# Splitting the feed-forward tail (hidden, SiLU, down projection, last norm) into halves and shifting them across stages and tiles

A Trainium2 kernel in raw Bass, reviewed for correctness before it was run.

## The reference

~~~python
import numpy as np
import jax
import jax.numpy as jnp
def _softmax(x, axis=-1):
    return jax.nn.softmax(x, axis=axis)
def _gelu(x):
    return jax.nn.gelu(x, approximate=True)
def _silu(x):
    return jax.nn.silu(x)
def _sigmoid(x):
    return jax.nn.sigmoid(x)
def _layernorm(x, axis=-1, eps=1e-05):
    m = jnp.mean(x, axis=axis, keepdims=True)
    v = jnp.var(x, axis=axis, keepdims=True)
    return (x - m) / jnp.sqrt(v + eps)
def _scatter_add(tgt, idx, src, axis=0):
    return tgt.at[idx].add(src)
def _segment_sum(src, seg, n):
    return jax.ops.segment_sum(src, seg, n)
kernel_name = 'mk_gnn_resnorm_d1_gnn_r8_9aa351'
def setup_inputs(seed: int=0):
    np.random.seed(seed)
    _w = jnp.asarray
    def _rec_inputs():
        import jax
        import jax.numpy as jnp
        _gk = jax.random.key(seed)
        x = -0.0003929 + 0.9999 * jax.random.normal(jax.random.fold_in(_gk, 1), (4096, 512), jnp.float32)
        src = jax.random.randint(jax.random.fold_in(_gk, 2), (131072,), 0, 4096, jnp.int32)
        dst = jnp.minimum((4096 * jax.random.uniform(jax.random.fold_in(_gk, 3), (131072,)) ** 2.0).astype(jnp.int32), 32767)
        _o = jnp.argsort(dst, stable=True)
        src = src[_o]
        dst = dst[_o]
        edge_attr_8 = -4.48278e-06 + 1.00019 * jax.random.normal(jax.random.fold_in(_gk, 12), (131072, 8), jnp.float32)
        return (x, src, dst, edge_attr_8)
    x, src, dst, edge_attr_8 = _rec_inputs()
    def _L0_gnn_setup():
        import jax, jax.numpy as jnp
        import numpy as np
        L, C, H, E = (4096, 512, 8, 131072)
        D = C // H
        HID = 1024
        EPS = 1e-05
        def _ln(x, g, b):
            mu = jnp.mean(x, axis=-1, keepdims=True)
            var = jnp.var(x, axis=-1, keepdims=True)
            return (x - mu) * jax.lax.rsqrt(var + EPS) * g + b
        def _sparse_attention(z, row, col, bias, Wq, bq, Wk, bk, Wv, bv, Wo, bo):
            q = (z @ Wq + bq).reshape(L, H, D)
            k = (z @ Wk + bk).reshape(L, H, D)
            v = (z @ Wv + bv).reshape(L, H, D)
            scale = 1.0 / jnp.sqrt(jnp.asarray(D, z.dtype))
            scores = jnp.einsum('ehd,ehd->eh', q[row], k[col]) * scale + bias
            m = jax.ops.segment_max(scores, row, num_segments=L)
            p = jnp.exp(scores - m[row])
            ssum = jax.ops.segment_sum(p, row, num_segments=L)
            alpha = p / ssum[row]
            out = jax.ops.segment_sum(alpha[:, :, None] * v[col], row, num_segments=L)
            return out.reshape(L, C) @ Wo + bo
        key = jax.random.key(seed)
        ks = jax.random.split(key, 12)
        s = 0.02
        inp = {'x': jax.random.normal(ks[0], (L, C), jnp.float32), 'row_index': jnp.sort(jax.random.randint(ks[1], (E,), 0, L)), 'col_index': jax.random.randint(ks[2], (E,), 0, L), 'att_bias': jax.random.normal(ks[3], (E, H), jnp.float32), 'Wq': jax.random.normal(ks[4], (C, C), jnp.float32) * s, 'bq': jnp.zeros((C,), jnp.float32), 'Wk': jax.random.normal(ks[5], (C, C), jnp.float32) * s, 'bk': jnp.zeros((C,), jnp.float32), 'Wv': jax.random.normal(ks[6], (C, C), jnp.float32) * s, 'bv': jnp.zeros((C,), jnp.float32), 'Wo': jax.random.normal(ks[7], (C, C), jnp.float32) * s, 'bo': jnp.zeros((C,), jnp.float32), 'ln1_g': jnp.ones((C,), jnp.float32), 'ln1_b': jnp.zeros((C,), jnp.float32), 'ln2_g': jnp.ones((C,), jnp.float32), 'ln2_b': jnp.zeros((C,), jnp.float32), 'W1': jax.random.normal(ks[8], (C, HID), jnp.float32) * s, 'b1': jnp.zeros((HID,), jnp.float32), 'W2': jax.random.normal(ks[9], (HID, C), jnp.float32) * s, 'b2': jnp.zeros((C,), jnp.float32)}
        return inp
    _L0_gnn_all = _L0_gnn_setup()
    _L0_gnn_in = {k: v for k, v in _L0_gnn_all.items() if k in ('Wq', 'bq', 'Wk', 'bk', 'Wv', 'bv', 'Wo', 'bo', 'ln1_g', 'ln1_b', 'ln2_g', 'ln2_b', 'W1', 'b1', 'W2', 'b2')}
    del _L0_gnn_all
    return {'x': x, 'src': src, 'dst': dst, 'edge_attr_8': edge_attr_8, 'L0_gnn_Wq': _L0_gnn_in['Wq'], 'L0_gnn_bq': _L0_gnn_in['bq'], 'L0_gnn_Wk': _L0_gnn_in['Wk'], 'L0_gnn_bk': _L0_gnn_in['bk'], 'L0_gnn_Wv': _L0_gnn_in['Wv'], 'L0_gnn_bv': _L0_gnn_in['bv'], 'L0_gnn_Wo': _L0_gnn_in['Wo'], 'L0_gnn_bo': _L0_gnn_in['bo'], 'L0_gnn_ln1_g': _L0_gnn_in['ln1_g'], 'L0_gnn_ln1_b': _L0_gnn_in['ln1_b'], 'L0_gnn_ln2_g': _L0_gnn_in['ln2_g'], 'L0_gnn_ln2_b': _L0_gnn_in['ln2_b'], 'L0_gnn_W1': _L0_gnn_in['W1'], 'L0_gnn_b1': _L0_gnn_in['b1'], 'L0_gnn_W2': _L0_gnn_in['W2'], 'L0_gnn_b2': _L0_gnn_in['b2']}
def reference(x, src, dst, edge_attr_8, L0_gnn_Wq, L0_gnn_bq, L0_gnn_Wk, L0_gnn_bk, L0_gnn_Wv, L0_gnn_bv, L0_gnn_Wo, L0_gnn_bo, L0_gnn_ln1_g, L0_gnn_ln1_b, L0_gnn_ln2_g, L0_gnn_ln2_b, L0_gnn_W1, L0_gnn_b1, L0_gnn_W2, L0_gnn_b2):
    import jax
    import jax.numpy as jnp
    def _L0_gnn_ref(x, att_bias, Wq, bq, Wk, bk, Wv, bv, Wo, bo, ln1_g, ln1_b, ln2_g, ln2_b, W1, b1, W2, b2, row_index, col_index):
        import jax, jax.numpy as jnp
        import numpy as np
        L, C, H, E = (4096, 512, 8, 131072)
        D = C // H
        HID = 1024
        EPS = 1e-05
        def _ln(x, g, b):
            mu = jnp.mean(x, axis=-1, keepdims=True)
            var = jnp.var(x, axis=-1, keepdims=True)
            return (x - mu) * jax.lax.rsqrt(var + EPS) * g + b
        def _sparse_attention(z, row, col, bias, Wq, bq, Wk, bk, Wv, bv, Wo, bo):
            q = (z @ Wq + bq).reshape(L, H, D)
            k = (z @ Wk + bk).reshape(L, H, D)
            v = (z @ Wv + bv).reshape(L, H, D)
            scale = 1.0 / jnp.sqrt(jnp.asarray(D, z.dtype))
            scores = jnp.einsum('ehd,ehd->eh', q[row], k[col]) * scale + bias
            m = jax.ops.segment_max(scores, row, num_segments=L)
            p = jnp.exp(scores - m[row])
            ssum = jax.ops.segment_sum(p, row, num_segments=L)
            alpha = p / ssum[row]
            out = jax.ops.segment_sum(alpha[:, :, None] * v[col], row, num_segments=L)
            return out.reshape(L, C) @ Wo + bo
        z = _ln(x, ln1_g, ln1_b)
        att = _sparse_attention(z, row_index, col_index, att_bias, Wq, bq, Wk, bk, Wv, bv, Wo, bo)
        x = x + att
        z = _ln(x, ln2_g, ln2_b)
        ff = jax.nn.silu(z @ W1 + b1) @ W2 + b2
        return x + ff
    x = _layernorm(x + _L0_gnn_ref(x, edge_attr_8, L0_gnn_Wq, L0_gnn_bq, L0_gnn_Wk, L0_gnn_bk, L0_gnn_Wv, L0_gnn_bv, L0_gnn_Wo, L0_gnn_bo, L0_gnn_ln1_g, L0_gnn_ln1_b, L0_gnn_ln2_g, L0_gnn_ln2_b, L0_gnn_W1, L0_gnn_b1, L0_gnn_W2, L0_gnn_b2, src, dst), axis=-1)
    return x
_drawn_inputs = setup_inputs
def setup_inputs(seed=0):
    import zlib
    import numpy as np
    out = dict(_drawn_inputs(seed))
    spreads = {'L0_gnn_bq': (0.0, 0.8),
     'L0_gnn_bk': (0.0, 2.0),
     'L0_gnn_bv': (0.0, 0.342),
     'L0_gnn_bo': (0.0, 0.1),
     'L0_gnn_ln1_g': (1.0, 0.6),
     'L0_gnn_ln1_b': (0.0, 0.8),
     'L0_gnn_ln2_g': (1.0, 0.6),
     'L0_gnn_ln2_b': (0.0, 0.8),
     'L0_gnn_b1': (0.0, 0.461),
     'L0_gnn_b2': (0.0, 0.1)}
    factors = {'L0_gnn_Wq': 8.0, 'L0_gnn_Wk': 8.0, 'edge_attr_8': 2.866}
    for name, (base, spread) in spreads.items():
        noise = np.random.default_rng([zlib.crc32(name.encode()), seed]).standard_normal(out[name].shape)
        drawn = base * np.exp(spread * noise) if base else spread * noise
        out[name] = jnp.asarray(drawn.astype(out[name].dtype))
    for name, factor in factors.items():
        out[name] = (out[name] * factor).astype(out[name].dtype)
    return out
~~~

## The kernel before

This version passed the check below.

Parts that the change does not touch are left out, as marked.

~~~python
from contextlib import ExitStack
import concourse.bass as bass
from concourse import mybir
F32 = mybir.dt.float32
BF16 = mybir.dt.bfloat16
I32 = mybir.dt.int32
ALU = mybir.AluOpType
ACT = mybir.ActivationFunctionType
AX = mybir.AxisListType
P = 128
HEADS = 8
GROUP = 8
SUB = GROUP // 2
STREAMS = 8
REC = 12
LO = 64
EPS = 1e-5
PAIRS = GROUP // 2
PEEL = 5
PAD_BIAS = -3.0e38
FLOOR = -1.0e38
TINY = 1.0e-30
RESET_AT = 400
NO_COL = 1 << 20
def layer_kernel(nc, x, src, dst, edge_bias, Wq, bq, Wk, bk, Wv, bv, Wo, bo, ln1_g, ln1_b,
                 ln2_g, ln2_b, W1, b1, W2, b2, out):
    L, C = x.shape
    E = src.shape[0]
    HID = W1.shape[1]
    D = C // HEADS
    NT = L // P
    KT = C // P
    HT = HID // P
    HI = L // LO
    COLS = E // P
    STEPS = COLS // STREAMS
    SPI = STEPS // NT
    TB = COLS // P
    RPP = L // P
    NBLK = E // GROUP + 2 * L
    SH = SUB * HEADS
    FOLD = P // SH
    PADN = 96
    SCALE = float(D) ** -0.5
    assert HT == 8 and FOLD == 4 and D % FOLD == 0 and NT > 1
    assert SPI % 2 == 0 and SPI * NT == STEPS and (NBLK * GROUP) % (P * PADN) == 0
    srcT = nc.dram_tensor("srcT", [COLS, P], F32, kind="Internal").ap()
    hiT = nc.dram_tensor("hiT", [COLS, P], F32, kind="Internal").ap()
    records = nc.dram_tensor("records", [NBLK * GROUP, REC], F32, kind="Internal").ap()
    row_info = nc.dram_tensor("row_info", [L, 4], F32, kind="Internal").ap()
    row_key = nc.dram_tensor("row_key", [L], F32, kind="Internal").ap()
    rows_ranked = nc.dram_tensor("rows_ranked", [L, 4], F32, kind="Internal").ap()
    n_groups = nc.dram_tensor("n_groups", [1, NT], I32, kind="Internal").ap()
    qx = nc.dram_tensor("qx", [L, 2 * C], F32, kind="Internal").ap()
    kv = nc.dram_tensor("kv", [L, 2 * C], F32, kind="Internal").ap()
    blocks = records.rearrange("(n g) r -> n (g r)", g=GROUP)
    with ExitStack() as ctx:
        def sb(name, shape, dt=F32):
            return ctx.enter_context(nc.sbuf_tensor(name, shape, dt))
        def sem(name):
            return ctx.enter_context(nc.semaphore(name))
        region_a = sb("region_a", [P, 2 * GROUP * 2 * C])
        KV = [region_a[:, h * GROUP * 2 * C:(h + 1) * GROUP * 2 * C].rearrange("p (s c) -> p s c", s=GROUP)
# ... lines 64 to 157 left out
        cols = [sb(f"cols{i}", [P, GROUP]) for i in range(2)]
        sc = [sb(f"sc{i}", [P, GROUP + 1, HEADS]) for i in range(2)]
        pr = [sb(f"pr{i}", [P, GROUP + 1, HEADS]) for i in range(2)]
        m_run = sb("m_run", [P, HEADS])
        m_new = sb("m_new", [P, HEADS])
# ... lines 163 to 165 left out
        bank = [ctx.enter_context(nc.psum_tensor(f"bank{i}", [P, 512], F32)) for i in range(8)]
# ... lines 167 to 170 left out
        scT_ps, sc_ps = bank[0][:, 0:2 * P], bank[4][:, 0:2 * SH]
        vT_ps, acc_ps = bank[1], bank[7]
        wo_ps = y_ps = bank[3]
        h_ps = bank[5:7]
        names = """kv00 kv01 kv02 kv03 kv10 kv11 kv12 kv13 rec_loaded src_loaded edges_loaded weights_loaded consts_a pad_ready
            table_cleared keys_ready turned turned_sb turned_out onehots_free onehots_ready hist_done prefix_in
            prefix_out info_ready info_out keys_loaded srcb0 srcb1 srcb_used hit_ready g_done sel_free oh1_ready
            counted1 table_ready pos_ready rec_ready scat0 scat1 x_loaded stats1 std1 z1_ready z1_turned z1_sb x_out
            qkv_done qkv_sb qkv_out rank_ready ranked ranked_loaded ng_ready ng_out phase1_dve phase1_act
            phase1_pe weights2 row_loaded row_used qx_loaded x_ready idx_set prods_ready scT_ready
            scT_sb_ready sc_summed sc_ready p_ready v_dve v_act y_taken summed vT_sb_ready acc_ready acc_taken
            att_ready att_turned
            att_sb wo_done z2_ready z2_turned z2_sb h_done0 h_done1 q_taken h_act h_ready y_done out_ready out_sent consts_c
            s_ready quiet restarted pool_held dve_held sp_held stats_end stats_mid std_end std_mid""".split()
        S = {n: sem(n) for n in names}
        SRCB = [S["srcb0"], S["srcb1"]]
        SCAT = [S["scat0"], S["scat1"]]
        DMA_COUNTS = [S[n] for n in ("kv00", "kv01", "kv02", "kv03", "kv10", "kv11", "kv12", "kv13", "rec_loaded")]
        H_DONE = [S["h_done0"], S["h_done1"]]
        KVS = [[S[f"kv{h}{pair}"] for pair in range(PAIRS)] for h in range(2)]
        block = ctx.enter_context(nc.Block())
        def load_count(eng, t):
            return eng.value_load(n_groups[0:1, bass.ds(t, 1)], min_val=1, max_val=NBLK)
        def next_count(eng, t, count):
            with eng.If(t < NT - 1):
                nxt = nc.s_assert_within(t + 1, 1, NT - 1, skip_runtime_bounds_check_because="the If has t < NT - 1")
                eng.reg_mov(count, load_count(eng, nxt))
        def tile_groups(eng, n, f, body, alone, reset=None):
            body(f, 0)
            for g in range(1, PEEL):
                with eng.If(n > g):
                    body((f + g) % 2, g)
                with eng.Else():
                    alone(g)
            assert PEEL % 2
            with eng.If(n > PEEL):
                with eng.Fori(PEEL // 2, n // 2) as i:
                    if reset:
                        reset()
                    body(1 - f, PEEL)
                    with eng.If(n > i * 2 + 2):
                        body(f, PEEL)
        def by_half(eng, groups, tile):
            with eng.If(eng.snap(groups) % 2 > 0):
                tile(1)
            with eng.Else():
                tile(0)
        @block.sync
        def _(sp):
# ... lines 220 to 238 left out
            for to, of in ((srcT, qx_row), (hiT, kv_row)):
                sp.dma_start(to.rearrange("(b c) e -> c b e", c=P),
                             of[:, 0:COLS].rearrange("p (b e) -> p b e", b=TB)).then_inc(S["turned_out"], 16)
            sp.wait_ge(S["info_ready"], 1)
            sp.dma_start(row_info.rearrange("(h l) w -> h (l w)", h=HI),
# ... lines 244 to 252 left out
            def load_chunks(st, b):
                sp.wait_ge(S["srcb_used"], st + 1)
                sp.dma_start(srcb[b], chunk[bass.ds(st, 1), :].broadcast_to([P, STREAMS * P])).then_inc(SRCB[b], 16)
                sp.dma_start(hib[b], chunk_hi[bass.ds(st, 1), :].broadcast_to([HI, STREAMS * P])).then_inc(SRCB[b], 16)
            sp.dma_start(x_in, x[0:P, :]).then_inc(S["x_loaded"], 16)
            for b in range(2):
                load_chunks(b, b)
            with sp.Fori(0, NT) as it:
                sp.wait_ge(S["x_loaded"], it * 16 + 16)
                sp.dma_start(qx[bass.ts(it, P), C:2 * C], x_in).then_inc(S["x_out"], 16)
                for j in range(2, SPI):
                    load_chunks(it * SPI + j, j % 2)
                with sp.If(it < NT - 1):
# ... lines 266 to 268 left out
                    sp.wait_ge(S["x_out"], it * 16 + 16)
                    sp.dma_start(x_in, x[bass.ts(nxt, P), :]).then_inc(S["x_loaded"], 16)
                    for b in range(2):
                        load_chunks(nxt * SPI + b, b)
                sp.wait_ge(S["qkv_sb"], it * 3 + 3)
                sp.sem_inc(S["sp_held"], 1)
                sp.dma_start(qx[bass.ts(it, P), 0:C], qx_row[:, 0:C]).then_inc(S["qkv_out"], 16)
                sp.dma_start(kv[bass.ts(it, P), :], kv_row).then_inc(S["qkv_out"], 16)
            sp.wait_ge(S["x_out"], 16 * NT)
            sp.wait_ge(S["phase1_pe"], 1)
# ... lines 279 to 288 left out
            with sp.Fori(0, NT) as t:
                sp.wait_ge(S["row_used"], t)
                sp.dma_start(row_w[:, :], rows_ranked[bass.ts(t, P), :]).then_inc(S["row_loaded"], 16)
        @block.gpsimd
        def _(pool):
# ... lines 294 to 301 left out
            pool.memset(pad_rec[:, :, HEADS + 1:REC], 0.0).then_inc(S["pad_ready"], 1)
            pool.memset(rec_w[0][:, :, HEADS + 1:REC], 0.0).then_inc(S["consts_c"], 1)
            pool.memset(rec_w[1][:, :, HEADS + 1:REC], 0.0).then_inc(S["consts_c"], 1)
            pool.memset(region_a[:, COLS * (HEADS + 6) + C:], 0.0).then_inc(S["consts_c"], 1)
            pool.wait_ge(S["consts_c"], 3)
            pool.wait_ge(S["table_cleared"], 16 * (NBLK * GROUP // (P * PADN)))
            with pool.Fori(0, NT) as it:
# ... lines 309 to 335 left out
            def load_records(h):
                pool.reg_add(n_rec, n_rec, 1)
                pool.indirect_dma_start(rec[h][:, :, :].rearrange("p s r -> p (s r)"), None, blocks,
                                        bass.IndirectOffsetOnAxis(ap=idx[h][:, 0:1], axis=0)).then_inc(S["rec_loaded"], 16)
            def add_biases():
                hold(S["qx_loaded"], pool.snap(n_tiles) * 16)
                hold(S["s_ready"], pool.snap(n_x))
                pool.reg_add(n_x, n_x, 1)
                pool.tensor_tensor(x_bo, row_qx[:, C:2 * C], bo_all[:, :], ALU.add)
                pool.tensor_tensor(x_b2, row_qx[:, C:2 * C], b2_all[:, :], ALU.add).then_inc(S["x_ready"], 1)
            def send():
                with pool.If(pool.snap(n_tiles) > 2):
                    hold(S["out_ready"], pool.snap(n_out) + 1)
                    pool.reg_add(n_out, n_out, 1)
                    pool.indirect_dma_start(out, bass.IndirectOffsetOnAxis(ap=out_idx[:, 0:1], axis=0),
                                            out_w, None).then_inc(S["out_sent"], 16)
            def gather(h):
                g = pool.snap(groups)
# ... lines 354 to 357 left out
                pool.tensor_copy(cols[h][:, :].bitcast(I32), rec[h][:, :, HEADS].bitcast(I32))
                pool.tensor_scalar(idx[1 - h][:, :], idx[h][:, :], 1.0, row_w[:, 2:3], ALU.add, ALU.min).then_inc(S["idx_set"], 1)
                pool.reg_add(n_idx, n_idx, 1)
                hold(S["idx_set"], k + 1)
# ... lines 362 to 384 left out
            with pool.Fori(0, NT) as t:
# ... lines 386 to 390 left out
                pool.indirect_dma_start(row_qx, None, qx,
                                        bass.IndirectOffsetOnAxis(ap=row_w[:, 0:1].bitcast(I32), axis=0)).then_inc(S["qx_loaded"], 16)
                def first_records(f):
                    k = pool.snap(n_idx)
# ... lines 395 to 416 left out
            for i in range(max(NT - 2, 0), NT):
                pool.wait_ge(S["out_ready"], i + 1)
                pool.indirect_dma_start(out, bass.IndirectOffsetOnAxis(ap=out_idx[:, 0:1], axis=0),
                                        out_w, None).then_inc(S["out_sent"], 16)
            hold(S["rec_loaded"], pool.snap(n_rec) * 16)
            pool.wait_ge(S["out_sent"], 16 * NT)
        @block.scalar
        def _(act):
            for i, to in enumerate((qx_row, kv_row)):
# ... lines 426 to 429 left out
                last.then_inc(S["turned_sb"], 1)
            act.wait_ge(S["consts_c"], 2)
            act.wait_ge(S["edges_loaded"], 32)
            act.wait_ge(S["weights_loaded"], 16 * 13)
            act.wait_ge(S["info_ready"], 1)
            with act.Fori(0, NT) as it:
# ... lines 436 to 440 left out
                def fill(j):
# ... lines 442 to 446 left out
                    act.copy(rec_w[j % 2][:, :, HEADS:HEADS + 1].rearrange("p s o -> p (s o)").bitcast(I32),
                             dst_i[:, bass.ds(st * STREAMS, STREAMS)]).then_inc(S["rec_ready"], 1)
                act.wait_ge(S["stats1"], it + 1)
                act.activation(std[:, :], mv[:, 1:2], ACT.Sqrt, bias=eps_t[:, :]).then_inc(S["std1"], 1)
# ... lines 451 to 461 left out
                for w, to in enumerate((qx_row[:, 0:C], kv_row[:, 0:C], kv_row[:, C:2 * C])):
                    act.wait_ge(S["qkv_done"], it * 3 + w + 1)
                    act.activation(to, qkv_ps[w][:, :], ACT.Copy, scale=SCALE if w == 0 else 1.0).then_inc(S["qkv_sb"], 1)
            act.drain()
            act.mul(b1_half[:, :], b1_col[:, :], 0.5).then_inc(S["phase1_act"], 1)
# ... lines 467 to 474 left out
            def take_scT():
                n = act.snap(n_scT)
                act.wait_ge(S["scT_ready"], n + 1)
                act.copy(scT_sb, scT_ps).then_inc(S["scT_sb_ready"], 1)
                act.reg_add(n_scT, n_scT, 1)
            def take_vT():
                n = act.snap(n_vT)
                act.wait_ge(S["summed"], n * PAIRS + 3 * PAIRS)
                act.wait_ge(S["acc_ready"], n)
                act.copy(vT_sb, vT_ps[:, :]).then_inc(S["vT_sb_ready"], 1)
                act.reg_add(n_vT, n_vT, 1)
            def turn_att(k):
                act.wait_ge(S["att_turned"], k)
                act.copy(attT, turn_ps[:, :]).then_inc(S["att_sb"], 1)
            def std_of(stats_sem, std_sem, k):
                act.wait_ge(stats_sem, k)
                act.activation(std[:, :], mv[:, 1:2], ACT.Sqrt, bias=eps_t[:, :]).then_inc(std_sem, 1)
            def turn_z2(k):
                act.wait_ge(S["z2_turned"], k)
                for c in range(KT):
                    last = act.activation(z2T[:, c * P:(c + 1) * P], turn_ps[:, c * P:(c + 1) * P], ACT.Identity,
                                          bias=ln2_cols[:, 1, c:c + 1], scale=ln2_cols[:, 0, c:c + 1])
                last.then_inc(S["z2_sb"], 1)
            def hidden(k, a):
                act.wait_ge(H_DONE[a], k)
                for c in range(a * HT // 2, (a + 1) * HT // 2):
                    ps = h_ps[c // 4][:, (c % 4) * P:(c % 4 + 1) * P]
                    act.activation(th[:, c * P:(c + 1) * P], ps, ACT.Tanh, bias=b1_half[:, c:c + 1], scale=0.5)
                    last = act.activation(hb[:, c * P:(c + 1) * P], ps, ACT.Identity, bias=b1_half[:, c:c + 1], scale=0.5)
                if a == 1:
                    last.then_inc(S["h_act"], 1)
            count = act.alloc_register("act_count")
            act.reg_mov(count, load_count(act, 0))
            with act.Fori(0, NT) as t:
                n = act.snap(count, min_val=1, max_val=NBLK)
                def norms(stage):
                    if stage == 0:
                        with act.If(t > 1):
                            act.reg_add(n_end, n_end, 1)
                            std_of(S["stats_end"], S["std_end"], act.snap(n_end))
                    if stage == 2:
                        with act.If(t > 0):
                            std_of(S["stats_mid"], S["std_mid"], t)
                def tail(stage):
                    if stage == 0:
                        with act.If(t > 0):
                            turn_att(t)
                    if stage == 2:
                        with act.If(t > 0):
                            turn_z2(t)
                    if stage == 3:
                        with act.If(t > 0):
                            hidden(t, 1)
                def middle(stage):
                    if stage == 1:
                        next_count(act, t, count)
                    if stage == 3:
                        with act.If(t > 0):
                            hidden(t, 0)
                def alone(stage):
                    norms(stage)
                    middle(stage)
                    tail(stage)
                def body(h, stage):
                    g = act.snap(groups)
                    take_scT()
                    if stage == 0:
                        with act.If(t > 0):
                            take_vT()
                    else:
                        take_vT()
                    norms(stage)
                    act.wait_ge(S["sc_ready"], g + 1)
                    act.activation(pr[h][:, :, :], sc[h][:, :, :], ACT.Exp).then_inc(S["p_ready"], 1)
                    act.drain()
                    for s in range(SUB, GROUP):
                        for hd in range(HEADS):
                            v = KV[h][:, s, C + hd * D:C + (hd + 1) * D]
                            last = act.activation(v, v, ACT.Copy, scale=pr[h][:, s, hd:hd + 1])
                        if s % 2:
                            last.then_inc(S["v_act"], 1)
                        if s == GROUP - 3:
                            middle(stage)
                    act.reg_add(groups, groups, 1)
                    tail(stage)
                by_half(act, groups, lambda f: tile_groups(act, n, f, body, alone))
            std_of(S["stats_end"], S["std_end"], NT - 1)
            take_vT()
# ... lines 563 to 565 left out
            for a in range(2):
                hidden(NT, a)
            std_of(S["stats_end"], S["std_end"], NT)
        @block.vector
        def _(dve):
# ... lines 571 to 647 left out
            with dve.Fori(0, NT) as it:
                def step(j):
# ... lines 650 to 664 left out
                    dve.wait_ge(S["g_done"], st + 1)
                    dve.tensor_tensor(sel, sel_ps[b][:, :], lo_oh[b][:, :, :].rearrange("p s l -> p (s l)"), ALU.mult).then_inc(S["sel_free"], 1)
                    dve.drain()
                    dve.tensor_reduce(base_w[:, :], sel.rearrange("p (s l) -> p s l", s=STREAMS), AX.X, ALU.add)
                    dve.drain()
                    dve.wait_ge(SCAT[b], (it * (SPI // 2) + j // 2) * 16 * STREAMS)
                    dve.tensor_tensor(pos_i[b][:, :], base_w[:, :], rank_w[:, :], ALU.add).then_inc(S["pos_ready"], 1)
                dve.wait_ge(S["x_loaded"], it * 16 + 16)
                dve.bn_stats(stats[:, :], x_in)
# ... lines 674 to 679 left out
                dve.wait_ge(S["z1_turned"], it)
                dve.tensor_scalar(z1, x_in, mv[:, 0:1], rstd[:, 0:1], ALU.subtract, ALU.mult).then_inc(S["z1_ready"], 1)
                step(1)
                dve.tensor_scalar(greater, keys_all, key_col[:, bass.ds(it, 1)], 0.0, ALU.is_gt, ALU.add,
# ... lines 684 to 712 left out
            def products(h):
# ... lines 714 to 716 left out
                for pair in range(PAIRS):
                    of = slice(2 * pair, 2 * pair + 2)
                    dve.wait_ge(KVS[h][pair], loaded)
                    dve.tensor_tensor(prods[:, of, :], KV[h][:, of, 0:C],
                                      q_w.unsqueeze(1).broadcast_to([P, 2, C]), ALU.mult).then_inc(S["prods_ready"], 1)
                dve.reg_add(n_prods, n_prods, 1)
                dve.reg_add(loads[h], loads[h], 1)
            def add_sum():
                n = dve.snap(n_acc)
                dve.wait_ge(S["acc_ready"], n + 1)
                dve.tensor_tensor(acc, acc, acc_ps[:, :], ALU.add).then_inc(S["acc_taken"], 1)
                dve.reg_add(n_acc, n_acc, 1)
            def add_weights(h):
                dve.tensor_reduce(l_sum[:, :], pr[h][:, 0:GROUP, :].rearrange("p s h -> p h s"), AX.X, ALU.add)
                dve.tensor_tensor(l_run[:, :], l_run[:, :], pr[h][:, GROUP, :], ALU.mult)
                dve.drain()
                dve.tensor_tensor(l_run[:, :], l_run[:, :], l_sum[:, :], ALU.add)
            def scale_acc(h):
                dve.tensor_tensor(heads(acc), heads(acc), pr[h][:, GROUP, :].unsqueeze(2).broadcast_to([P, HEADS, D]), ALU.mult)
                dve.drain()
            def statistics(ps, stats_sem):
# ... lines 738 to 740 left out
            def residual_stats(k):
                dve.wait_ge(S["x_ready"], k)
                dve.wait_ge(S["wo_done"], k)
                dve.tensor_tensor(z2, wo_ps[:, :], x_bo, ALU.add)
                dve.drain()
                statistics(z2, S["stats_mid"])
            def residual(k):
                dve.tensor_tensor(s_w, z2, x_b2, ALU.add).then_inc(S["s_ready"], 1)
                dve.wait_ge(S["std_mid"], k)
                dve.reciprocal(rstd[:, :], std[:, :])
                dve.drain()
                dve.tensor_scalar(z2, z2, mv[:, 0:1], rstd[:, 0:1], ALU.subtract, ALU.mult).then_inc(S["z2_ready"], 1)
            def silu(k):
                dve.wait_ge(S["h_act"], k)
                dve.scalar_tensor_tensor(hT, th, 1.0, hb, ALU.add, ALU.mult).then_inc(S["h_ready"], 1)
            def last_stats():
                dve.wait_ge(S["y_done"], dve.snap(n_out) + 1)
                dve.tensor_tensor(s_w, s_w, y_ps[:, :], ALU.add).then_inc(S["y_taken"], 1)
                dve.drain()
                statistics(s_w, S["stats_end"])
            def last_norm(column):
                dve.wait_ge(S["std_end"], dve.snap(n_out) + 1)
                dve.reciprocal(rstd[:, :], std[:, :])
                dve.drain()
                hold(S["out_sent"], dve.snap(n_out) * 16)
                dve.reg_add(n_out, n_out, 1)
                dve.tensor_copy(out_idx[:, :], perm[:, column].bitcast(I32))
                dve.tensor_scalar(out_w, s_w, mv[:, 0:1], rstd[:, 0:1], ALU.subtract, ALU.mult)
                dve.drain().then_inc(S["out_ready"], 1)
            def finish():
                add_sum()
# ... lines 772 to 775 left out
                dve.drain()
                dve.tensor_tensor(heads(att), heads(acc), l_inv[:, :].unsqueeze(2).broadcast_to([P, HEADS, D]), ALU.mult).then_inc(S["att_ready"], 1)
            count = dve.alloc_register("dve_count")
            dve.reg_mov(count, load_count(dve, 0))
            with dve.Fori(0, NT) as t:
                n = dve.snap(count, min_val=1, max_val=NBLK)
                dve.drain()
                hold(S["qx_loaded"], t * 16 + 16)
                dve.tensor_copy(q_w, row_qx[:, 0:C]).then_inc(S["q_taken"], 1)
                dve.drain()
                def gap(stage):
                    if stage == 3:
                        next_count(dve, t, count)
                    if stage == 0:
                        with dve.If(t > 1):
                            last_stats()
                    if stage == 1:
                        with dve.If(t > 1):
                            last_norm(bass.ds(t, 1))
                    if stage == 2:
                        with dve.If(t > 0):
                            residual_stats(t)
                    if stage == 4:
                        with dve.If(t > 0):
                            silu(t)
                def tail(stage):
                    if stage == 2:
                        with dve.If(t > 0):
                            residual(t)
                def alone(stage):
                    gap(stage)
                    tail(stage)
                def body(h, stage):
                    g = dve.snap(groups)
                    products(h)
                    if stage > 1:
                        add_sum()
                    if stage > 0:
                        dve.drain()
                        add_weights(1 - h)
                    gap(stage)
                    if stage == 0:
                        dve.memset(m_run[:, :], FLOOR)
                    s_all = sc[h][:, 0:GROUP, :]
                    dve.wait_ge(S["sc_summed"], g + 1)
                    dve.tensor_tensor(s_all, sc_ps.rearrange("p (s h) -> p s h", s=GROUP), bias_w[h][:, :, :], ALU.add)
                    dve.drain()
                    dve.tensor_reduce(m_new[:, :], s_all.rearrange("p s h -> p h s"), AX.X, ALU.max)
                    dve.drain()
                    dve.tensor_tensor(m_new[:, :], m_new[:, :], m_run[:, :], ALU.max)
                    dve.drain()
                    dve.tensor_tensor(s_all, s_all, m_new[:, :].unsqueeze(1).broadcast_to([P, GROUP, HEADS]), ALU.subtract)
                    dve.tensor_tensor(sc[h][:, GROUP, :], m_run[:, :], m_new[:, :], ALU.subtract).then_inc(S["sc_ready"], 1)
                    dve.drain()
                    dve.tensor_copy(m_run[:, :], m_new[:, :])
                    if stage > 0:
                        scale_acc(1 - h)
                    dve.wait_ge(S["p_ready"], g + 1)
                    for s0 in range(0, SUB, 2):
                        v = KV[h][:, s0:s0 + 2, C:2 * C].rearrange("p s (h d) -> p s h d", h=HEADS)
                        dve.tensor_tensor(v, v, pr[h][:, s0:s0 + 2, :].unsqueeze(3).broadcast_to([P, 2, HEADS, D]),
                                          ALU.mult).then_inc(S["v_dve"], 1)
                    tail(stage)
                    if stage == 0:
                        with dve.If(t > 0):
                            finish()
                        dve.drain()
                        dve.memset(l_run[:, :], 0.0)
                        dve.memset(acc, 0.0)
                    dve.reg_add(groups, groups, 1)
                by_half(dve, groups, lambda f: tile_groups(dve, n, f, body, alone, reset))
                with dve.If(n > 1):
                    add_sum()
                    dve.drain()
                def close(f):
                    add_weights(1 - f)
                    scale_acc(1 - f)
                dve.drain()
                by_half(dve, groups, close)
            last_stats()
            last_norm(slice(NT, NT + 1))
            finish()
            residual_stats(NT)
            residual(NT)
            silu(NT)
            last_stats()
            last_norm(slice(NT + 1, NT + 2))
        @block.tensor
        def _(pe):
            pe.wait_ge(S["keys_ready"], 1)
            for i, of in enumerate((src_f, hi_f)):
                for b in range(TB):
                    last = pe.transpose(bank[2 * i + b // 4][:, (b % 4) * P:(b % 4 + 1) * P], of[:, b * P:(b + 1) * P], ident[:, :])
                    if b % 4 == 3 or b == TB - 1:
                        last.then_inc(S["turned"], 1)
            pe.wait_ge(S["turned_sb"], 2)
            pe.matmul(count_ps, zeros_bf[:, 0:HI], zeros_bf[:, :], start=True, stop=True)
# ... lines 873 to 921 left out
                    project(j - 1)
                for w in range(SPI - 1, 3):
                    project(w)
            pe.wait_ge(S["qkv_done"], 3 * NT)
            pe.sem_inc(S["phase1_pe"], 1)
            pe.wait_ge(S["qkv_sb"], 3 * NT)
            pe.wait_ge(S["sel_free"], STEPS + 1)
            pe.wait_ge(S["weights2"], 48)
            pe.wait_ge(S["ng_out"], 16)
            groups = pe.alloc_register("pe_groups")
            n_scT = pe.alloc_register("pe_scT")
            n_acc = pe.alloc_register("pe_acc")
            for r in (groups, n_scT, n_acc):
                pe.reg_mov(r, 0)
            pe.sem_inc(S["summed"], 2 * PAIRS)
            pe.sem_inc(S["y_taken"], 1)
            prod_cols = prods.rearrange("p s (h j i) -> p i (s h) j", h=HEADS, j=FOLD)
            def sum_d(a):
                n = pe.snap(n_scT)
                pe.wait_ge(S["prods_ready"], n * PAIRS + (a + 1) * (PAIRS // 2))
                for i in range(D // FOLD):
                    last = pe.matmul(scT_ps[:, a * P:(a + 1) * P], prod_cols[:, i, a * SH:(a + 1) * SH], ident[:, :],
                                     start=i == 0, stop=i == D // FOLD - 1, is_transpose=True)
                if a == 1:
                    last.then_inc(S["scT_ready"], 1)
            def turn_scores():
                n = pe.snap(n_scT)
                pe.wait_ge(S["sc_ready"], n)
                pe.wait_ge(S["scT_sb_ready"], n + 1)
                for a in range(2):
                    last = pe.matmul(sc_ps[:, a * SH:(a + 1) * SH], scT_sb[:, a * P:(a + 1) * P], fold[:, :], start=True, stop=True)
                last.then_inc(S["sc_summed"], 1)
                pe.reg_add(n_scT, n_scT, 1)
            def turn_sum():
                n = pe.snap(n_acc)
                pe.wait_ge(S["vT_sb_ready"], n + 1)
                pe.wait_ge(S["acc_taken"], n)
# ... lines 959 to 979 left out
            def turn_att(k):
# ... lines 981 to 983 left out
                last.then_inc(S["att_turned"], 1)
            def out_proj(k, a):
                if a == 0:
                    pe.wait_ge(S["y_taken"], k)
                    pe.wait_ge(S["att_sb"], k)
                for c in range(a * KT // 2, (a + 1) * KT // 2):
                    last = pe.matmul(wo_ps[:, :], attT[:, c * P:(c + 1) * P], Wo_sb[:, c, :], start=c == 0, stop=c == KT - 1)
                if a == 1:
                    last.then_inc(S["wo_done"], 1)
            def turn_z2(k):
                pe.wait_ge(S["z2_ready"], k)
                for c in range(KT):
                    last = pe.transpose(turn_ps[:, c * P:(c + 1) * P], z2[:, c * P:(c + 1) * P], ident[:, :])
                last.then_inc(S["z2_turned"], 1)
            def up(k, a):
                if a == 0:
                    pe.wait_ge(S["z2_sb"], k)
                for m in range(a * HT // 2, (a + 1) * HT // 2):
                    for c in range(KT):
                        last = pe.matmul(h_ps[m // 4][:, (m % 4) * P:(m % 4 + 1) * P], W1_sb[:, c, m * P:(m + 1) * P],
                                         z2T[:, c * P:(c + 1) * P], start=c == 0, stop=c == KT - 1)
                last.then_inc(H_DONE[a], 1)
            def down(k, a):
                if a == 0:
                    pe.wait_ge(S["s_ready"], k)
                    pe.wait_ge(S["h_ready"], k)
                for m in range(a * HT // 2, (a + 1) * HT // 2):
                    last = pe.matmul(y_ps[:, :], hT[:, m * P:(m + 1) * P], W2_sb[:, m, :], start=m == 0, stop=m == HT - 1)
                if a == 1:
                    last.then_inc(S["y_done"], 1)
            def behind(k, stage, a):
                if stage in (0, 2):
                    if a == 1:
                        (turn_att if stage == 0 else turn_z2)(k)
                else:
                    {1: out_proj, 3: up, 4: down}[stage](k, a)
            count = pe.alloc_register("pe_count")
            pe.reg_mov(count, load_count(pe, 0))
            with pe.Fori(0, NT) as t:
                n = pe.snap(count, min_val=1, max_val=NBLK)
                def tail(stage, a):
                    if (stage, a) == (1, 1):
                        next_count(pe, t, count)
                    if stage < PEEL and (stage not in (0, 2) or a == 1):
                        with pe.If(t > 0):
                            behind(t, stage, a)
                def alone(stage):
                    for a in range(2):
                        tail(stage, a)
                def body(h, stage):
                    if stage == 0:
                        with pe.If(t > 0):
                            sum_v(1 - h, PAIRS - 2)
                    else:
                        sum_v(1 - h, PAIRS - 2)
                    sum_d(0)
                    sum_d(1)
                    if stage == 0:
                        with pe.If(t > 0):
                            last_pair(1 - h)
                    else:
                        last_pair(1 - h)
                    turn_scores()
                    tail(stage, 0)
                    if stage == 0:
                        with pe.If(t > 0):
                            turn_sum()
                    else:
                        turn_sum()
                    for pair in range(PAIRS // 2):
                        sum_v(h, pair)
                    tail(stage, 1)
                by_half(pe, n_scT, lambda f: tile_groups(pe, n, f, body, alone))
            def rest(h):
                sum_v(h, PAIRS - 2)
                last_pair(h)
            by_half(pe, groups, rest)
            turn_sum()
            for stage in range(PEEL):
                for a in range(2):
                    behind(NT, stage, a)
_INS = ["x", "src", "dst", "edge_attr_8"] + ["L0_gnn_" + n for n in (
    "Wq", "bq", "Wk", "bk", "Wv", "bv", "Wo", "bo", "ln1_g", "ln1_b", "ln2_g", "ln2_b", "W1", "b1", "W2", "b2")]
def kernel(**inputs):
    import numpy as _np
    import concourse.bacc as _bacc
    from concourse import mybir as _mybir
    from concourse.bass_utils import run_bass_kernel_spmd as _run
    nc = _bacc.Bacc("TRN2", target_bir_lowering=False, num_devices=1)
    arrays, args = {}, []
    for name in _INS:
        a = _np.ascontiguousarray(inputs[name])
        arrays[f"in_{name}_dram"] = a
        args.append(nc.dram_tensor(f"in_{name}_dram", a.shape, _mybir.dt.from_np(a.dtype), kind="ExternalInput").ap())
    shape = inputs["x"].shape
    args.append(nc.dram_tensor("out_0_dram", shape, _mybir.dt.float32, kind="ExternalOutput").ap())
# ... lines 1080 to 1083 left out
~~~

## The change

The change spreads the feed-forward work of the previous tile more evenly over the peeled stages. `hidden`, `silu` and `down` are handled in halves with a semaphore pair each, and the second half of `silu` and `down` moves to stage 0 of the next tile. The final statistics move to stage 1, with `last_norm` placed after the scores are handed over. On the Scalar engine the exponential is issued ahead of the copy of the summed values, so that the Vector engine gets its weights earlier.

~~~diff
--- before.py
+++ after.py
@@ -179,14 +179,15 @@
             qkv_done qkv_sb qkv_out rank_ready ranked ranked_loaded ng_ready ng_out phase1_dve phase1_act
             phase1_pe weights2 row_loaded row_used qx_loaded x_ready idx_set prods_ready scT_ready
             scT_sb_ready sc_summed sc_ready p_ready v_dve v_act y_taken summed vT_sb_ready acc_ready acc_taken
             att_ready att_turned
-            att_sb wo_done z2_ready z2_turned z2_sb h_done0 h_done1 q_taken h_act h_ready y_done out_ready out_sent consts_c
+            att_sb wo_done z2_ready z2_turned z2_sb h_done0 h_done1 h_act0 h_act1 h_ready0 h_ready1 q_taken y_done out_ready out_sent consts_c
             s_ready quiet restarted pool_held dve_held sp_held stats_end stats_mid std_end std_mid""".split()
         S = {n: sem(n) for n in names}
         SRCB = [S["srcb0"], S["srcb1"]]
         SCAT = [S["scat0"], S["scat1"]]
         DMA_COUNTS = [S[n] for n in ("kv00", "kv01", "kv02", "kv03", "kv10", "kv11", "kv12", "kv13", "rec_loaded")]
+        H_ACT, H_READY = [S["h_act0"], S["h_act1"]], [S["h_ready0"], S["h_ready1"]]
         H_DONE = [S["h_done0"], S["h_done1"]]
         KVS = [[S[f"kv{h}{pair}"] for pair in range(PAIRS)] for h in range(2)]
         block = ctx.enter_context(nc.Block())
         def load_count(eng, t):
@@ -500,16 +501,15 @@
                 for c in range(a * HT // 2, (a + 1) * HT // 2):
                     ps = h_ps[c // 4][:, (c % 4) * P:(c % 4 + 1) * P]
                     act.activation(th[:, c * P:(c + 1) * P], ps, ACT.Tanh, bias=b1_half[:, c:c + 1], scale=0.5)
                     last = act.activation(hb[:, c * P:(c + 1) * P], ps, ACT.Identity, bias=b1_half[:, c:c + 1], scale=0.5)
-                if a == 1:
-                    last.then_inc(S["h_act"], 1)
+                last.then_inc(H_ACT[a], 1)
             count = act.alloc_register("act_count")
             act.reg_mov(count, load_count(act, 0))
             with act.Fori(0, NT) as t:
                 n = act.snap(count, min_val=1, max_val=NBLK)
                 def norms(stage):
-                    if stage == 0:
+                    if stage == 1:
                         with act.If(t > 1):
                             act.reg_add(n_end, n_end, 1)
                             std_of(S["stats_end"], S["std_end"], act.snap(n_end))
                     if stage == 2:
@@ -521,32 +521,32 @@
                             turn_att(t)
                     if stage == 2:
                         with act.If(t > 0):
                             turn_z2(t)
-                    if stage == 3:
-                        with act.If(t > 0):
-                            hidden(t, 1)
                 def middle(stage):
                     if stage == 1:
                         next_count(act, t, count)
                     if stage == 3:
                         with act.If(t > 0):
                             hidden(t, 0)
+                    if stage == 4:
+                        with act.If(t > 0):
+                            hidden(t, 1)
                 def alone(stage):
                     norms(stage)
                     middle(stage)
                     tail(stage)
                 def body(h, stage):
                     g = act.snap(groups)
                     take_scT()
+                    norms(stage)
+                    act.wait_ge(S["sc_ready"], g + 1)
+                    act.activation(pr[h][:, :, :], sc[h][:, :, :], ACT.Exp).then_inc(S["p_ready"], 1)
                     if stage == 0:
                         with act.If(t > 0):
                             take_vT()
                     else:
                         take_vT()
-                    norms(stage)
-                    act.wait_ge(S["sc_ready"], g + 1)
-                    act.activation(pr[h][:, :, :], sc[h][:, :, :], ACT.Exp).then_inc(S["p_ready"], 1)
                     act.drain()
                     for s in range(SUB, GROUP):
                         for hd in range(HEADS):
                             v = KV[h][:, s, C + hd * D:C + (hd + 1) * D]
@@ -749,11 +749,12 @@
                 dve.wait_ge(S["std_mid"], k)
                 dve.reciprocal(rstd[:, :], std[:, :])
                 dve.drain()
                 dve.tensor_scalar(z2, z2, mv[:, 0:1], rstd[:, 0:1], ALU.subtract, ALU.mult).then_inc(S["z2_ready"], 1)
-            def silu(k):
-                dve.wait_ge(S["h_act"], k)
-                dve.scalar_tensor_tensor(hT, th, 1.0, hb, ALU.add, ALU.mult).then_inc(S["h_ready"], 1)
+            def silu(k, a):
+                of = slice(a * HID // 2, (a + 1) * HID // 2)
+                dve.wait_ge(H_ACT[a], k)
+                dve.scalar_tensor_tensor(hT[:, of], th[:, of], 1.0, hb[:, of], ALU.add, ALU.mult).then_inc(H_READY[a], 1)
             def last_stats():
                 dve.wait_ge(S["y_done"], dve.snap(n_out) + 1)
                 dve.tensor_tensor(s_w, s_w, y_ps[:, :], ALU.add).then_inc(S["y_taken"], 1)
                 dve.drain()
@@ -787,24 +788,29 @@
                     if stage == 3:
                         next_count(dve, t, count)
                     if stage == 0:
                         with dve.If(t > 1):
-                            last_stats()
+                            silu(dve.snap(n_out) + 1, 1)
                     if stage == 1:
                         with dve.If(t > 1):
-                            last_norm(bass.ds(t, 1))
+                            last_stats()
                     if stage == 2:
                         with dve.If(t > 0):
                             residual_stats(t)
                     if stage == 4:
                         with dve.If(t > 0):
-                            silu(t)
+                            silu(t, 0)
+                def late(stage):
+                    if stage == 1:
+                        with dve.If(t > 1):
+                            last_norm(bass.ds(t, 1))
                 def tail(stage):
                     if stage == 2:
                         with dve.If(t > 0):
                             residual(t)
                 def alone(stage):
                     gap(stage)
+                    late(stage)
                     tail(stage)
                 def body(h, stage):
                     g = dve.snap(groups)
                     products(h)
@@ -829,8 +835,9 @@
                     dve.drain()
                     dve.tensor_copy(m_run[:, :], m_new[:, :])
                     if stage > 0:
                         scale_acc(1 - h)
+                    late(stage)
                     dve.wait_ge(S["p_ready"], g + 1)
                     for s0 in range(0, SUB, 2):
                         v = KV[h][:, s0:s0 + 2, C:2 * C].rearrange("p s (h d) -> p s h d", h=HEADS)
                         dve.tensor_tensor(v, v, pr[h][:, s0:s0 + 2, :].unsqueeze(3).broadcast_to([P, 2, HEADS, D]),
@@ -851,14 +858,16 @@
                     add_weights(1 - f)
                     scale_acc(1 - f)
                 dve.drain()
                 by_half(dve, groups, close)
+            silu(NT - 1, 1)
             last_stats()
             last_norm(slice(NT, NT + 1))
             finish()
             residual_stats(NT)
             residual(NT)
-            silu(NT)
+            silu(NT, 0)
+            silu(NT, 1)
             last_stats()
             last_norm(slice(NT + 1, NT + 2))
         @block.tensor
         def _(pe):
@@ -930,9 +939,10 @@
             pe.wait_ge(S["ng_out"], 16)
             groups = pe.alloc_register("pe_groups")
             n_scT = pe.alloc_register("pe_scT")
             n_acc = pe.alloc_register("pe_acc")
-            for r in (groups, n_scT, n_acc):
+            n_down = pe.alloc_register("pe_down")
+            for r in (groups, n_scT, n_acc, n_down):
                 pe.reg_mov(r, 0)
             pe.sem_inc(S["summed"], 2 * PAIRS)
             pe.sem_inc(S["y_taken"], 1)
             prod_cols = prods.rearrange("p s (h j i) -> p i (s h) j", h=HEADS, j=FOLD)
@@ -1003,29 +1013,35 @@
                         last = pe.matmul(h_ps[m // 4][:, (m % 4) * P:(m % 4 + 1) * P], W1_sb[:, c, m * P:(m + 1) * P],
                                          z2T[:, c * P:(c + 1) * P], start=c == 0, stop=c == KT - 1)
                 last.then_inc(H_DONE[a], 1)
             def down(k, a):
+                pe.wait_ge(H_READY[a], k)
                 if a == 0:
                     pe.wait_ge(S["s_ready"], k)
-                    pe.wait_ge(S["h_ready"], k)
                 for m in range(a * HT // 2, (a + 1) * HT // 2):
                     last = pe.matmul(y_ps[:, :], hT[:, m * P:(m + 1) * P], W2_sb[:, m, :], start=m == 0, stop=m == HT - 1)
                 if a == 1:
                     last.then_inc(S["y_done"], 1)
             def behind(k, stage, a):
                 if stage in (0, 2):
                     if a == 1:
                         (turn_att if stage == 0 else turn_z2)(k)
-                else:
-                    {1: out_proj, 3: up, 4: down}[stage](k, a)
+                elif stage < 4:
+                    (out_proj if stage == 1 else up)(k, a)
+                elif a == 0:
+                    down(k, 0)
             count = pe.alloc_register("pe_count")
             pe.reg_mov(count, load_count(pe, 0))
             with pe.Fori(0, NT) as t:
                 n = pe.snap(count, min_val=1, max_val=NBLK)
                 def tail(stage, a):
                     if (stage, a) == (1, 1):
                         next_count(pe, t, count)
-                    if stage < PEEL and (stage not in (0, 2) or a == 1):
+                    if (stage, a) == (0, 0):
+                        with pe.If(t > 1):
+                            pe.reg_add(n_down, n_down, 1)
+                            down(pe.snap(n_down), 1)
+                    if stage < PEEL and (stage not in (0, 2) or a == 1) and (stage, a) != (4, 1):
                         with pe.If(t > 0):
                             behind(t, stage, a)
                 def alone(stage):
                     for a in range(2):
@@ -1058,11 +1074,13 @@
                 sum_v(h, PAIRS - 2)
                 last_pair(h)
             by_half(pe, groups, rest)
             turn_sum()
+            down(NT - 1, 1)
             for stage in range(PEEL):
                 for a in range(2):
                     behind(NT, stage, a)
+            down(NT, 1)
 _INS = ["x", "src", "dst", "edge_attr_8"] + ["L0_gnn_" + n for n in (
     "Wq", "bq", "Wk", "bk", "Wv", "bv", "Wo", "bo", "ln1_g", "ln1_b", "ln2_g", "ln2_b", "W1", "b1", "W2", "b2")]
 def kernel(**inputs):
     import numpy as _np
~~~

## The check

The check is the build for the chip, then a run in the instruction-level simulator with its race detector on. The run must end, and the outputs must be finite and agree with the reference within bounds. The ways it can end:

A. it passes
B. a data race: two accesses to the same memory (SBUF, PSUM or DRAM) that nothing orders, a PSUM bank conflict among them
C. a semaphore race: a wait that different increments can meet, or an increment or clear that is not ordered with a wait and can change what the wait sees
D. deadlock or hang: instructions wait on each other for ever, whether the build finds the cycle, the simulator stops, or the run times out
E. NaN or inf turns up in an output or on the way
F. wrong values: finite, but they differ from the reference by more than the check allows
G. a read of memory that was never written or still holds another tile's data, or an access out of bounds
H. the build refuses the kernel: no space, an operand or instruction that the hardware rules do not allow, or a check of the builder such as low-precision accumulation
I. the chip stops the program with an error

## The review, before the run

**Counts inside the loop**
- `silu(dve.snap(n_out) + 1, 1)` at stage 0 of trip t has n_out = t-2, so it handles tile t-1. `H_ACT[1]` reaches t-1 in ACT's `middle(4)` of the trip before. Safe.
- PE's `n_down` becomes 1 at t = 2, so `down(1, 1)` follows `down(1, 0)` from stage 4 of trip 1. Safe.
- `y_done` reaches t-1 at PE stage 0. `last_stats` waits for it in `gap(1)`, and ACT's `norms(1)` and DVE's `late(1)` follow. `out_proj(t, 0)` waits for `y_taken` = t, which `gap(1)` gives before DVE waits for `sc_summed`. No cycle.
- `alone` keeps the same order when a tile has fewer than five groups.

**Buffers**
- Bank 3 (`wo_ps = y_ps`) now holds an open accumulation from stage 4 to stage 0 of the next trip. In the tile loop and the epilogue, only `out_proj` and `down` write it, and `out_proj` waits for `y_taken`.
- `down(k, 0)` still waits for `s_ready`, so the read of `wo_ps` is over.
- `hT`, `th` and `hb` are used in disjoint halves. DVE rewrites `hT` only after `last_stats` has waited for `y_done`. ACT rewrites `th` and `hb` only behind `H_DONE`, which follows a later DVE `z2_ready`.
- Banks 5 and 6 are refilled after `z2_sb`, which ACT issues after both earlier `hidden` halves.
- `mv` and `std`: `std_end` is consumed in `late(1)` before `residual_stats` in `gap(2)`. Safe.
- Exp before `take_vT`: the write of `pr[h]` is ordered by `sc_ready`, behind DVE's earlier reads. The `act.drain()` still stands between Exp and its use as `scale`. PE's `turn_sum` in a body now needs that body's Exp, whose inputs do not depend on that `turn_sum`.

**The epilogue, least trusted**

With NT = 32, the loop runs `last_stats` at t = 2..31, so `stats_end` is 30. It runs `down(·, 1)` for tiles 1..30, so `y_done` is 30. Previously `down(31, 1)` ran at stage 4 of the last trip, and `y_done` was already on its way to 31 when the loop ended.

The three engines then do this:
- ACT, unchanged by the diff, runs `std_of(S["stats_end"], S["std_end"], NT - 1)` and then `take_vT()`. It waits for `stats_end` >= 31.
- DVE runs `silu(NT - 1, 1)`, which passes because `H_ACT[1]` is 31. Then `last_stats()` waits for `y_done` >= 31, and only this call can raise `stats_end` to 31.
- PE runs `by_half(pe, groups, rest)`, `turn_sum()`, then `down(NT - 1, 1)`. Only this `down` raises `y_done` to 31.

`turn_sum` waits for `pe.wait_ge(S["vT_sb_ready"], n + 1)`. With G groups in all, both `take_vT` and `turn_sum` ran G-1 times in the loop, since both skip stage 0 of tile 0. So PE needs `vT_sb_ready` = G, which only ACT's epilogue `take_vT()` supplies.

That closes a ring. ACT waits for DVE's `stats_end`, DVE waits for PE's `y_done`, and PE waits in `turn_sum` for ACT's `vT_sb_ready`. Each increment sits behind the wait that blocks its engine. No data or timing avoids it.

Putting `take_vT()` before ACT's `std_of(..., NT - 1)`, or `down(NT - 1, 1)` before PE's `turn_sum()`, would break the ring.

**Other points**
- Two extra semaphores and one PE register are unlikely to exhaust anything.
- The arithmetic is the same with the halves split; no numeric risk is visible.
- The aliasing of `th`, `hb` and `hT` lies in lines not shown, which leaves a small race risk.

Chances: A 3%, B 2%, C 1%, D 91%, E 0.5%, F 1%, G 0.5%, H 0.7%, I 0.3%.

Forecast: D

## The result

The version deadlocked.

~~~text
DeadlockException: Deadlock detected!
simulate(): machine quiescent with 7 timeline(s) still parked — deadlock:
  core 0 I-1798: parked on SemWait { wait: SyncWait { sync_type: semaphore, id: 192, ant_name: Some("out_ready"), wait_mode: sem_ge_imm, wait_value: Some(31), wait_reg: None }, receive_overhead_ns: 8 }
  core 0 I-3176: parked on SemWait { wait: SyncWait { sync_type: semaphore, id: 201, ant_name: Some("stats_end"), wait_mode: sem_ge_imm, wait_value: Some(31), wait_reg: None }, receive_overhead_ns: 8 }
  core 0 I-5026: parked on SemWait { wait: SyncWait { sync_type: semaphore, id: 191, ant_name: Some("y_done"), wait_mode: sem_ge_reg, wait_value: None, wait_reg: Some("DVE_tmp_5023") }, receive_overhead_ns: 7 }
  core 0 I-5027: parked on DeviceAcquire { device: Engine { engine: DVE, component: WAIT_STAGE }, role: OTHER, parts: DeviceParts { mask: 65535, mode: 0 } }
  core 0 I-7721: parked on SemWait { wait: SyncWait { sync_type: semaphore, id: 174, ant_name: Some("vT_sb_ready"), wait_mode: sem_ge_reg, wait_value: None, wait_reg: Some("PE_tmp_7718") }, receive_overhead_ns: 12 }
  core 0 I-7804: parked on SemWait { wait: SyncWait { sync_type: semaphore, id: 97, ant_name: Some("barrier_Pool_Activation_PE_DVE_SP_release"), wait_mode: sem_ge_imm, wait_value: Some(1), wait_reg: None }, receive_overhead_ns: 0 }
  core 0 I-7969: parked on DeviceAcquire { device: Engine { engine: Activation, component: WAIT_STAGE }, role: OTHER, parts: DeviceParts { mask: 65535, mode: 0 } }
  Core 0: ACT waits for DVE, DVE waits for PE, PE waits for ACT.
  The program has branches, so an instruction said to be still to come may never run.
  Core 0: ACT is stuck at I-3176 (Activation, kernel.py:492): stats_end (Sem201) is 30 and must be >= 31. DVE I-5030 (BNStatsAggregate, kernel.py:740) would add 1, but comes 4 instructions after I-5026, where DVE is stuck; 1 more instruction would add to it.
  Core 0: DVE is stuck at I-5026 (TensorTensor, kernel.py:759): y_done (Sem191) is 30 and must be >= 31. PE I-7731 (Matmult, kernel.py:1021) would add 1, but comes 8 instructions after I-7721, where PE is stuck; 1 more instruction would add to it.
  Core 0: PE is stuck at I-7721 (EventSemaphore, just before kernel.py:970): vT_sb_ready (Sem174) is 144 and must be >= 145. ACT I-3185 (TensorCopy, kernel.py:485) would add 1, but comes 3 instructions after I-3176, where ACT is stuck.
[cut]
~~~

## The repair

A later version passed the same check. Against the failing version:

~~~diff
--- before.py
+++ after.py
@@ -1068,20 +1068,20 @@
                         turn_sum()
                     for pair in range(PAIRS // 2):
                         sum_v(h, pair)
                     tail(stage, 1)
                 by_half(pe, n_scT, lambda f: tile_groups(pe, n, f, body, alone))
             def rest(h):
                 sum_v(h, PAIRS - 2)
                 last_pair(h)
             by_half(pe, groups, rest)
+            down(NT - 1, 1)
             turn_sum()
-            down(NT - 1, 1)
             for stage in range(PEEL):
                 for a in range(2):
                     behind(NT, stage, a)
             down(NT, 1)
 _INS = ["x", "src", "dst", "edge_attr_8"] + ["L0_gnn_" + n for n in (
     "Wq", "bq", "Wk", "bk", "Wv", "bv", "Wo", "bo", "ln1_g", "ln1_b", "ln2_g", "ln2_b", "W1", "b1", "W2", "b2")]
 def kernel(**inputs):
     import numpy as _np
     import concourse.bacc as _bacc
~~~

## Why

The fault is the order of the epilogues after the tile loops. NT is 4096 / 128 = 32.

Before the change, `down(31, 1)` ran on PE in stage 4 of the last trip, ahead of everything PE does after the loop. The change delays the second half by one tile: it runs under `pe.If(t > 1)` at stage 0. The trips t = 2..31 therefore cover tiles 1..30, and `y_done` is 30 when the loop ends. Tile 31's half moved into the epilogue, where it was placed behind `turn_sum()`.

The three epilogues stand in this code order:

- ACT: `std_of(S["stats_end"], S["std_end"], NT - 1)`, which waits for 31, then `take_vT()`, whose copy adds to `vT_sb_ready`.
- DVE: `silu(NT - 1, 1)`, then `last_stats()`. That waits for `y_done` >= n_out + 1, and its `statistics` then adds to `stats_end`. `last_norm` ran in trips 2..31, so n_out is 30 and the wait is for 31.
- PE: `by_half(pe, groups, rest)`, then `turn_sum()`, which waits for `vT_sb_ready` >= n + 1, then `down(NT - 1, 1)`, which adds to `y_done`.

On each engine the wait comes before the increment the next engine needs. ACT waits for DVE's `stats_end`, DVE for PE's `y_done`, and PE for ACT's `vT_sb_ready`.

The tool message has these numbers: `stats_end` is 30 of 31, `y_done` 30 of 31, and `vT_sb_ready` 144 of 145. The last pair is the one-group lag. `take_vT` and `turn_sum` both skip stage 0 of trip 0, so each ran one time fewer than there are groups, and the missing run is in the epilogues. The park on `out_ready` >= 31 is a consequence: Pool's closing loop starts at i = NT - 2 = 30 and waits for i + 1, which only the `last_norm` behind DVE's stuck `last_stats` could supply.

ACT's order, `std_of` before `take_vT`, is older than the change. It did no harm while `y_done` could reach 31 without PE's closing `turn_sum()`.

The repair moves one line: `down(NT - 1, 1)` now stands before `turn_sum()`. Its wait is `H_READY[1]` >= 31. DVE's `silu(NT - 1, 1)` gives that before DVE blocks, since ACT's `hidden(31, 1)` already ran at stage 4 of trip 31. So `y_done` reaches 31, `last_stats` raises `stats_end`, ACT passes `std_of` and runs `take_vT()`, and `turn_sum()` gets its 145. `take_vT()` also needs `summed`, for which PE's `rest` stays in front of both lines.

This cures the fault: it removes an edge of the ring and weakens no wait. Nothing else differs between the two versions, so the split semaphores, the later statistics and norm, and the earlier Exp are not at fault.

Putting `take_vT()` ahead of `std_of(..., NT - 1)` on ACT would also break the ring by this reading; not run. The message does not name the engine parked at I-7804 on the closing barrier. That does not bear on the ring.

## On a chip

It would hang there too: the three waits can never be met, whatever the timing. The Trainium skill's "Debugging Trainium Hangs" names an unsatisfiable set of semaphore waits as a cause of kernel hangs, and the ring itself follows from the code; no chip run is shown.

## The review in hindsight

The review was right in letter and cause. The deciding step was to leave the loop and list the three epilogues side by side, with numbers: "`stats_end` is 30", "`y_done` is 30", and the observation that `take_vT` and `turn_sum` each ran G-1 times.

The tool confirmed each figure; G is 145. The review also compared with the old version: "Previously `down(31, 1)` ran at stage 4 of the last trip". That explains why ACT's untouched order had been harmless until then.

Of its two proposed repairs, the later version uses the second, `down(NT - 1, 1)` before `turn_sum()`. The other is not run. The run shows no real flaw in the reasoning.

## What to carry to other kernels

When work is delayed by one trip of a software pipeline, its last instance moves into the epilogue, and its place among the other drained steps must be chosen anew. Write the epilogue of each engine in code order with the semaphore values at loop exit, and check that no wait still unmet there stands before an increment that its own supplier needs, directly or through the waits of further engines. Include engines whose epilogue the change leaves alone: an old order there can become one side of a ring.
